# A change to a kernel

A Trainium2 kernel in raw Bass. Each change is traced through the code before it is run; then its result is given, and at the end why.

## The inputs

The reference program's inputs, by name, type and shape:

~~~text
L0_attn_a_x: float32 [1, 2048, 128]
L0_attn_a_W_qkv: float32 [128, 384]
L0_attn_a_q_scale: float32 [128]
L0_attn_a_k_scale: float32 [128]
L0_attn_a_W_out: float32 [128, 128]
L0_attn_b_key_w: float32 [128, 128]
L0_attn_b_key_b: float32 [128]
L0_attn_b_vq_w: float32 [256, 128]
L0_attn_b_out_w: float32 [128, 128]
L0_attn_b_out_b: float32 [128]
L0_ffn_W_r: float32 [128, 128]
L0_ffn_W_k: float32 [128, 128]
L0_ffn_W_v: float32 [128, 128]
L0_ffn_mu_r: float32 [128]
L0_ffn_mu_k: float32 [128]
L1_attn_a_Wq: float32 [128, 128]
L1_attn_a_Wk: float32 [128, 128]
L1_attn_a_Wv: float32 [128, 128]
L1_attn_a_Wo: float32 [128, 128]
L1_attn_a_gn_w: float32 [128]
L1_attn_a_gn_b: float32 [128]
L1_attn_b_Wq: float32 [128, 128]
L1_attn_b_Wk: float32 [128, 128]
L1_attn_b_Wv: float32 [128, 128]
L1_attn_b_Wo: float32 [128, 128]
L1_attn_b_gamma: float32 [128]
L1_attn_b_beta: float32 [128]
L1_attn_b_Wg1: float32 [128, 8]
L1_attn_b_Wg2: float32 [8, 128]
L1_ffn_gate_w: float32 [128, 8]
L1_ffn_w1: float32 [8, 128, 512]
L1_ffn_w2: float32 [8, 512, 128]
L1_ffn_w3: float32 [8, 128, 512]
~~~

## The kernel

This version passes the check below. Parts that the changes do not touch are left out, as marked.

~~~python
import concourse.bass as bass
from concourse import mybir
from contextlib import ExitStack
FP32 = mybir.dt.float32
BF16 = mybir.dt.bfloat16
FP16 = mybir.dt.float16
U32 = mybir.dt.uint32
ACT = mybir.ActivationFunctionType
ALU = mybir.AluOpType
AX = mybir.AxisListType
T = 2048
D = 128
H = 16
HD = D // H
P = 128
NT = T // P
CH = 512
NC = T // CH
TPC = CH // P
E = 8
F = 512
NF = F // P
TOP = 2
ST = TOP * NT + E - 1
PARTS = 3
PRODUCTS = [(0, 0), (1, 0), (2, 0), (0, 1), (1, 1), (0, 2)]
PAIRS = H // 2
# ... lines 28 to 31 left out
GH = 4
NG = H // GH
NEG = -1.0e30
MASKED = -1.0e38
C_IDENT = 0
C_PICK = C_IDENT + P
C_HEAD = C_PICK + HD * P
C_RET = C_HEAD + P
C_LT = C_RET + 1
C_RANK = C_LT + 1
C_QMASK = C_RANK + E
C_COUNT = C_QMASK + P
C_PART = C_COUNT + P
C_F32 = C_PART + 1
WEIGHTS = [("qkv", 3 * D), ("wout", D), ("wr", D), ("wk", D), ("wv", D), ("hk", D), ("hv", D), ("hq", D), ("ho", D),
           ("rq", D), ("rk", D), ("rv", D), ("ro", D), ("lq", D), ("lk", D), ("lv", D), ("lo", D), ("lg1", HD),
           ("gate", E)]
VECTORS = ["key_b", "mu_r", "mu_k", "gn_w", "gn_b", "gamma", "beta"]
LOADS = 1 + len(WEIGHTS) + len(VECTORS)
def build(nc, io):
    ctx = ExitStack()
    with ctx:
        def sb(name, shape, dt=FP32):
            return ctx.enter_context(nc.sbuf_tensor(name, shape, dt))
        stage_sems = []
        def sem(name):
            stage_sems.append(nc.alloc_semaphore(name=name))
            return stage_sems[-1]
        def end_stage():
            with nc.Block() as block:
                @block.gpsimd
                def _(pool):
                    nc.clear_and_free_semaphores(stage_sems)
            stage_sems.clear()
        x = sb("x", [P, NT, D])
        xn = sb("xn", [P, NT, D])
# ... lines 68 to 74 stand in the diff
        w["lg2"] = sb("w_lg2", [HD, D])
        vec = sb("vec", [P, len(VECTORS)])
        col = {name: vec[:, i:i + 1] for i, name in enumerate(VECTORS)}
        out_bias = sb("out_bias", [P, D])
        w1 = sb("w1", [P, E, F])
        w3 = sb("w3", [P, E, F])
        w2 = sb("w2", [P, E, NF, D])
        stats = sb("stats", [P, 2 * NT, 6])
        small = sb("small", [P, 10, 2 * NT])
        neghalf = sb("neghalf", [P, NT])
        arena = sb("arena", [P, 24 * 1024 + 8])
        ps = ctx.enter_context(nc.psum_tensor("ps", [P, 8, CH], FP32))
        ident = cst[:, C_IDENT:C_IDENT + P]
        pick = cst[:, C_PICK:C_PICK + HD * P].rearrange("p (e m) -> p e m", e=HD)
        head_mean = cst[:, C_HEAD:C_HEAD + P]
# ... lines 90 to 96 stand in the diff
        loaded = ctx.enter_context(nc.semaphore("loaded"))
        moe_loaded = ctx.enter_context(nc.semaphore("moe_loaded"))
        class Chain:
            def __init__(self, eng, s):
                self.eng, self.s, self.n = eng, s, 0
            def __call__(self, ins):
                self.n += 1
                ins.then_inc(self.s, 1)
                self.eng.wait_ge(self.s, self.n)
        class Norm:
            def __init__(self, name, src, dst, n, eps, banks=(0, 1)):
                self.src, self.dst, self.n, self.eps, self.banks = src, dst, n, eps, banks
                self.chain = sem(name + "_chain")
                self.var_ready = sem(name + "_var_ready")
                self.rstd_ready = sem(name + "_rstd_ready")
                self.normed = sem(name + "_normed")
                self.turned = sem(name + "_turned")
                self.out = sem(name + "_out")
            def vector(self, dve, after=lambda g: None):
                n = self.n
                link = Chain(dve, self.chain)
                st = stats[:, 0:n, :]
                me, se, mo, so = st[:, :, 1], st[:, :, 2], st[:, :, 4], st[:, :, 5]
                mean, diff, m2, sq, var = (small[:, i, 0:n] for i in range(5))
                nc.vector.tensor_tensor(mean, me, mo, ALU.add)
                nc.vector.tensor_tensor(diff, me, mo, ALU.subtract)
                link(nc.vector.tensor_tensor(m2, se, so, ALU.add))
                nc.vector.tensor_tensor(sq, diff, diff, ALU.mult)
                nc.vector.tensor_scalar(mean, mean, 0.5, None, ALU.mult)
                link(nc.vector.tensor_scalar(m2, m2, 1.0 / D, self.eps, ALU.mult, ALU.add))
                nc.vector.scalar_tensor_tensor(out=var, in0=sq, scalar=0.25, in1=m2, op0=ALU.mult,
                                               op1=ALU.add).then_inc(self.var_ready, 1)
                for g in range(n // 4):
                    dve.wait_ge(self.rstd_ready, g + 1)
# ... lines 131 to 141 left out
                for g in groups or range(self.n // 4):
                    pe.wait_ge(self.normed, g + 1)
                    if g >= 2:
                        pe.wait_ge(self.out, g - 1)
                    for i in range(4):
                        ins = nc.tensor.transpose(ps[:, self.banks[g % 2], i * P:(i + 1) * P],
                                                  self.dst[:, 4 * g + i, :], ident)
                    ins.then_inc(self.turned, 1)
            def scalar(self, act, groups=None):
                for g in groups or range(self.n // 4):
                    act.wait_ge(self.turned, g + 1)
                    nc.scalar.copy(xT[:, g * CH:(g + 1) * CH], ps[:, self.banks[g % 2], :]).then_inc(self.out, 1)
        def statistics(tiles, src):
            for t in tiles:
                ins = nc.vector.bn_stats(stats[:, t, :], src[:, t, :])
            return ins
        def x_statistics(dve, added, c):
            if c >= 0:
                dve.wait_ge(added, c + 1)
                statistics(range(c * TPC, (c + 1) * TPC), x)
        def attention_order(STEPS, UNIT, u0, MAXIMA, m0):
            NS, NU, NM = len(STEPS), len(UNIT), len(MAXIMA)
            LATENCY, SWITCH, MASK = 0.17, 0.06, 0.12
            plan = []
            pe, dve, act, slots = 0.0, 0.0, 0.0, 0
            row, slot, whole = [0.0, 0.0], [0.0, 0.0], False
            given, su, sj, pv, tm, tv = 0, 0, 0, 0, 0, 0
            exp_end, pv_end, split_end, set_end, o_end = [], [], [], [], []
            def product(side, columns, diagonal):
                nonlocal pe
                start = max(pe, row[side])
                pe = start + 0.01
                row[side] = start + columns / 2400 + 0.005 + MASK * diagonal
            while pv < NU or tv < NS:
# ... lines 176 to 182 stand in the diff
                    can["turn values"] = (max(free, o_end[tv]), pe + 1.0)
                if su < NU and UNIT[su][0] < len(set_end) and su - pv < 2:
                    n = GH * su + sj
# ... lines 186 to 192 stand in the diff
                ready = [w for w in can if can[w][0] <= pe]
                what = min(ready, key=lambda w: can[w][1]) if ready else min(can, key=lambda w: can[w])
                pe = max(pe, can[what][0])
                if what in ("max", "scores") and whole:
                    pe += SWITCH
                    row, whole = [pe, pe], False
                if what in ("turn max", "turn values", "values") and not whole:
                    pe, whole = max(pe, *row) + SWITCH, True
                if what == "max":
                    k, t, n, kc, width = MAXIMA[given]
                    for side in (0, 1):
                        product(side, width, kc == STEPS[k][1])
                    dve = max(dve, max(row) + LATENCY) + 0.166 + 0.0019 * width
                    slot[slots % 2] = dve + 0.06
                    plan.append((what, given))
                    given += 1
                    if given == m0[k + 1]:
                        dve += 0.25
                        split_end.append(dve + 1.7)
                if what == "turn max":
                    pe += 0.12
                    dve = max(dve, pe + LATENCY) + 0.2
                    slot[slots % 2] = dve + 0.06
                    set_end.append(dve + 2.6)
                    plan.append((what, tm))
                    tm += 1
                if what == "turn values":
                    pe += 1.0
                    dve = max(dve, pe + LATENCY) + 0.6
                    slot[slots % 2] = dve + 0.06
                    plan.append((what, tv))
                    tv += 1
                if what in ("max", "turn max", "turn values"):
# ... lines 226 to 232 stand in the diff
                    act = start + 0.227 + 0.00075 * (CH - off)
                    exp_end.append(act)
                    plan.append((what, su, sj))
                    sj += 1
                    if sj == GH:
                        su, sj = su + 1, 0
                if what == "values":
                    k, _, off = UNIT[pv]
                    pe += (CH - off) / 500 + 0.02
                    pv_end.append(pe + 0.2)
                    plan.append((what, pv))
                    pv += 1
                    if pv == u0[k + 1]:
                        act = max(act, pe + LATENCY) + 0.5
                        o_end.append(act + 0.06)
            return plan
        def softmax_attention():
            QK = PAIRS * T // 2
            Qs, Ks = (arena[:, i * QK:(i + 1) * QK].bitcast(FP16).rearrange("p (n t) -> p n t", n=PAIRS) for i in (0, 1))
            at = 2 * QK
            parts = arena[:, at:at + 3 * 2 * CH].bitcast(FP16).rearrange("p (b s r t) -> p b s r t", b=2, s=2, r=PARTS)
            at += 3 * 2 * CH
            probs = arena[:, at:at + 2 * GH * CH].rearrange("p (b j q) -> p b j q", b=2, j=GH)
            rest = arena[:, at:at + 2 * 2 * CH].rearrange("p (b s t) -> p b s t", b=2, s=2)
            at += 2 * GH * CH
            osb = arena[:, at:at + 2 * CH].rearrange("p (b q) -> p b q", b=2)
            vg = [big[:].rearrange("p e f -> p (e f)").rearrange("p (t h m) -> p t h m", t=NT // 2, h=H) for big in (w1, w3)]
            qk = w2[:].rearrange("p e f d -> p (e f d)").rearrange("p (c s t d) -> p c s t d", c=NC, s=2, t=TPC)
            ctxt = xn
            with ExitStack() as mem:
                def own(name, shape, dt=FP32):
                    return mem.enter_context(nc.sbuf_tensor(name, shape, dt))
                rec = own("rec", [P, 2, TPC, GH])
                mpart = own("mpart", [P, GH, TPC, NC])
                negmax = own("negmax", [P, 2, GH, TPC])
                mwide = own("mwide", [P, GH, P // GH], FP16)
                mparts = mwide[:, :, 0:PARTS * TPC].rearrange("p j (r t) -> p j r t", r=PARTS)
                mrow = own("mrow", [P, P], FP16)
                ident16 = own("ident16", [P, P], FP16)
                srow = own("srow", [P, 2, D])
                scol = own("scol", [P, 2])
                smax = own("smax", [P, 2])
                srec = own("srec", [P, 2])
                spread = own("spread", [P, 2])
# ... lines 277 to 283 stand in the diff
                tables_loaded = sem("a_tables_loaded")
                scales_loaded = sem("a_scales_loaded")
                extra_loaded = sem("a_extra_loaded")
                link_sem = sem("a_link")
                x_var = sem("a_x_var")
                x_rstd = sem("a_x_rstd")
                x_bias = sem("a_x_bias")
                x_normed = sem("a_x_normed")
                x_turned = sem("a_x_turned")
                x_out = sem("a_x_out")
                projected = sem("a_projected")
                qk_out = sem("a_qk_out")
                v_out = sem("a_v_out")
                qk_var = sem("a_qk_var")
                qk_rstd = sem("a_qk_rstd")
                qk_normed = sem("a_qk_normed")
                qk_turned = sem("a_qk_turned")
                scaled = sem("a_scaled")
                high = sem("a_high")
                rest_ready = sem("a_rest_ready")
                mid = sem("a_mid")
                low = sem("a_low")
                stored = [sem(f"a_stored{c}") for c in range(NC)]
                stacked = [sem(f"a_stacked{c}") for c in range(NC)]
                def small_x(i, c):
                    return small[:, i, c * TPC:(c + 1) * TPC]
                with nc.Block() as block:
                    @block.sync
                    def _(sp):
                        for c in range(NC):
                            sp.dma_start(x[:, c * TPC:(c + 1) * TPC, :],
                                         io["x"].rearrange("a (t p) d -> p (a t) d", p=P)[:, c * TPC:(c + 1) * TPC, :]).then_inc(x_loaded[c], 16)
                            if c == 0:
                                sp.dma_start(cst[:], io["cst"]).then_inc(tables_loaded, 16)
                                sp.dma_start(w["qkv"][:], io["qkv"]).then_inc(qkv_loaded, 16)
                        sp.dma_start(masks32[:], io["masks"]).then_inc(masks_loaded, 16)
                        for i, name in enumerate(("q_scale", "k_scale")):
                            sp.dma_start(srow[:, i, :], io[name].rearrange("(a n) -> a n", a=1).to_broadcast([P, D])).then_inc(scales_loaded, 16)
                            sp.dma_start(scol[:, i:i + 1], io[name].rearrange("(n a) -> n a", a=1)).then_inc(scales_loaded, 16)
                        for i, stack_of in enumerate((Qs, Ks)):
                            for side in (0, 1):
                                row = 64 * side + MROW
# ... lines 326 to 330 left out
                        for i, name in enumerate(VECTORS):
                            sp.dma_start(vec[:, i:i + 1], io[name].rearrange("(n a) -> n a", a=1)).then_inc(loaded, 16)
                        def store(c):
                            row = PAIRS * CH
                            for s in (0, 1):
                                r = 0
                                for n in (3, 2, 1):
                                    for side in (0, 1):
                                        half = slice(side * P // 2, (side + 1) * P // 2)
# ... lines 340 to 343 left out
                                        sp.dma_start(bass.AP(tensor=stacks[s].tensor, offset=((c * 2 + side) * MROW + r * HD) * row,
                                                             ap=[[CH, P // 2], [HD * row, n], [1, CH]]), src).then_inc(stored[c], 16)
                                    r += n
                        def stack(c):
                            sp.wait_ge(stored[c], 16 * 12)
                            for side in (0, 1):
                                for dst, src in ((Qs, stacks[0]), (Ks, stacks[1])):
                                    sp.dma_start(dst[64 * side:64 * side + MROW, :, c * CH:(c + 1) * CH],
                                                 src[c, side].rearrange("r (n t) -> r n t", n=PAIRS)).then_inc(stacked[c], 16)
# ... lines 353 to 359 left out
                    def _(pool):
# ... lines 361 to 376 left out
                        for half in vg:
                            nc.gpsimd.memset(half[:, :, :, HD:HD + 1], 1.0)
                            nc.gpsimd.memset(half[:, :, :, HD + 1:P // GH], 0.0)
                    @block.vector
                    def _(dve):
# ... lines 382 to 425 left out
                        def scales():
                            dve.wait_ge(scales_loaded, 64)
                            link(nc.vector.scalar_tensor_tensor(out=srow[:], in0=srow[:], scalar=-1.0, in1=srow[:], op0=ALU.mult, op1=ALU.max))
                            link(nc.vector.tensor_reduce(out=smax[:], in_=srow[:], axis=AX.X, op=ALU.max))
# ... lines 430 to 442 left out
                        nc.vector.tensor_copy(cstb[:], masks32[:])
# ... lines 444 to 539 left out
                        x_normalise(1)
                        take_qkv(0)
                        take_x(1)
                        x_normalise(2)
                        take_qkv(1)
                        take_x(2)
                        x_normalise(3)
                        take_high(0)
                        take_qkv(2)
                        take_x(3)
                        take_mid(0)
                        take_high(1)
                        take_qkv(3)
                        take_mid(1)
                        take_high(2)
                        take_mid(2)
                        take_high(3)
                        take_mid(3)
                STEPS = [(g, c) for c in range(NC) for g in (0, 1)] + [(g, c) for c in reversed(range(NC)) for g in (2, 3)]
                NS = len(STEPS)
                UNIT = [(k, kt, max(0, (kt - c * TPC) * P)) for k, (_, c) in enumerate(STEPS) for kt in range(TPC * (c + 1))]
                u0 = [next(u for u, unit in enumerate(UNIT) if unit[0] == k) for k in range(NS)] + [len(UNIT)]
                MAXIMA = [(k, t, n, kc, CH if kc < c else (t + 1) * P) for k, (_, c) in enumerate(STEPS)
                          for t in range(TPC) for n in (0, 1) for kc in range(c + 1)]
                m0 = [next(m for m, item in enumerate(MAXIMA) if item[0] == k) for k in range(NS)] + [len(MAXIMA)]
                PLAN = attention_order(STEPS, UNIT, u0, MAXIMA, m0)
                RING = {(p[0], p[1]): m for m, p in enumerate(p for p in PLAN if p[0] in ("max", "turn max", "turn values"))}
                ring_ready = sem("a_ring_ready")
                ring_read = sem("a_ring_read")
                max_made = sem("a_max_made")
                max_link = sem("a_max_link")
                max_split = sem("a_max_split")
                max_set = sem("a_max_set")
                st_ready = sem("a_st_ready")
                exp_done = sem("a_exp_done")
# ... lines 575 to 580 stand in the diff
                    def _(sp):
                        for k, (g, c) in enumerate(STEPS):
                            sp.wait_ge(ring_read, RING["turn max", k] + 1)
                            for j in range(GH):
                                row = 64 * (j % 2) + MROW
                                sp.dma_start(Qs[row:row + PARTS, 2 * g + j // 2, c * CH:(c + 1) * CH],
                                             mrow[j * P // GH:j * P // GH + PARTS * TPC, :]).then_inc(max_set, 16)
                            sp.wait_ge(max_set, 16 * GH * (k + 1))
                    @block.gpsimd
                    def _(pool):
                        n = 0
                        def link(ins):
                            nonlocal n
# ... lines 594 to 600 stand in the diff
                                pool.wait_ge(ring_ready, RING["turn max", k - 1] + 1)
                            link(nc.gpsimd.tensor_scalar(m, m, 1.0 / ONE, None, ALU.mult))
                            link(nc.gpsimd.tensor_copy(mparts[:, :, 0, :], m))
# ... lines 604 to 609 stand in the diff
                            if what not in ("max", "turn max", "turn values"):
                                continue
                            m = RING[what, n]
                            bank = RB + 2 * (m % 2)
                            dve.wait_ge(ring_ready, m + 1)
                            if what == "max":
                                k, t, pl, kc, width = MAXIMA[n]
                                nc.vector.tensor_reduce(out=mpart[:, 2 * pl:2 * pl + 2, t, kc], in_=ps[:, bank:bank + 2, 0:width],
                                                        axis=AX.X, op=ALU.max).then_inc(ring_read, 1)
                                if n + 1 == m0[k + 1]:
                                    dve.wait_ge(ring_read, m + 1)
                                    if k >= 1:
                                        dve.wait_ge(max_split, k)
                                    nc.vector.tensor_reduce(out=negmax[:, 0], in_=mpart[:, :, :, 0:kc + 1],
                                                            axis=AX.X, op=ALU.max, negate=True).then_inc(max_made, 1)
                                    dve.wait_ge(max_made, k + 1)
                            if what == "turn max":
                                if n >= 1:
                                    dve.wait_ge(max_set, 16 * GH * n)
                                nc.vector.tensor_copy(mrow[:], ps[:, bank, 0:P // 2].bitcast(FP16)).then_inc(ring_read, 1)
                            if what == "turn values":
                                g, c = STEPS[n]
                                o = ps[:, bank, :].rearrange("p (t j m) -> p t j m", t=TPC, j=GH)
                                nc.vector.reciprocal(rec[:, n % 2], o[:, :, :, HD]).then_inc(keep_link, 1)
                                dve.wait_ge(keep_link, n + 1)
                                nc.vector.tensor_tensor(
                                    ctxt[:, c * TPC:(c + 1) * TPC, g * GH * HD:(g + 1) * GH * HD].rearrange("p t (j d) -> p t j d", j=GH),
                                    o[:, :, :, 0:HD],
                                    rec[:, n % 2].rearrange("p t (j a) -> p t j a", a=1).to_broadcast([P, TPC, GH, HD]),
                                    ALU.mult).then_inc(ring_read, 1)
                    @block.tensor
                    def _(pe):
                        def free_slot(what, n):
                            m = RING[what, n]
                            if m >= 2:
                                pe.wait_ge(ring_read, m - 1)
# ... lines 646 to 654 stand in the diff
                            k, t, pl, kc, width = MAXIMA[n]
                            g, c = STEPS[k]
                            if n == m0[k]:
                                pe.wait_ge(stacked[c], 64)
                            bank = free_slot("max", n)
                            for side in (0, 1):
                                ins = nc.tensor.matmul(ps[:, bank + side, 0:width],
                                                       rows(Qs, side, 2 * g + pl, (c * TPC + t) * P, (c * TPC + t + 1) * P),
# ... lines 663 to 669 stand in the diff
                            g, c = STEPS[k]
                            n = GH * u + j
                            if kt == 0 and j == 0:
# ... lines 673 to 688 stand in the diff
                                ins = nc.tensor.matmul(ps[32 * j:32 * j + 32, O, off:CH], vg[kt // (NT // 2)][:, kt % (NT // 2), g * GH + j, :],
                                                       probs[:, u % 2, j, off:CH], start=kt == 0, stop=u + 1 == u0[k + 1])
                            ins.then_inc(pv_done, 1)
                        for what, n, *j in PLAN:
                            if what == "max":
                                scores_for_max(n)
                            if what == "scores":
                                scores(n, j[0])
                            if what == "values":
                                values(n)
                            if what == "turn max":
                                pe.wait_ge(max_split, n + 1)
                                bank = free_slot(what, n)
                                nc.tensor.transpose(ps[:, bank, 0:P // 2].bitcast(FP16),
                                                    mwide[:].rearrange("p j m -> p (j m)"), ident16[:]).then_inc(ring_ready, 1)
                            if what == "turn values":
                                pe.wait_ge(o_out, n + 1)
                                bank = free_slot(what, n)
                                for t in range(TPC):
                                    ins = nc.tensor.transpose(ps[:, bank, t * P:(t + 1) * P], osb[:, n % 2, t * P:(t + 1) * P], ident)
                                ins.then_inc(ring_ready, 1)
                    @block.scalar
                    def _(act):
                        for what, n, *j in PLAN:
                            if what == "scores":
                                k, kt, off = UNIT[n]
                                if n >= 2 and j[0] == 0:
                                    act.wait_ge(pv_done, n - 1)
                                act.wait_ge(st_ready, GH * n + j[0] + 1)
                                nc.scalar.activation(probs[:, n % 2, j[0], off:CH], ps[:, (GH * n + j[0]) % ST, off:CH],
                                                     ACT.Exp, scale=exp_scale[:, 0:1]).then_inc(exp_done, 1)
                            if what == "values":
                                k = UNIT[n][0]
                                if n + 1 == u0[k + 1]:
                                    act.wait_ge(pv_done, n + 1)
                                    if k >= 2:
                                        act.wait_ge(ring_ready, RING["turn values", k - 2] + 1)
                                    nc.scalar.copy(osb[:, k % 2, :], ps[:, O, :]).then_inc(o_out, 1)
                project_out("a_out", ctxt, w["wout"], None)
        def project_out(name, src, weight, source_norm):
            turned = sem(name + "_turned")
            copied = sem(name + "_copied")
            product = sem(name + "_product")
            added = sem(name + "_added")
            with nc.Block() as block:
# ... lines 734 to 739 left out
                def _(pe):
                    def turn(g):
# ... lines 742 to 746 left out
                    turn(0)
                    turn(1)
                    for g in range(NC):
# ... lines 750 to 755 left out
                        ins.then_inc(product, 1)
                        if g + 2 < NC:
                            turn(g + 2)
# ... lines 759 to 764 left out
                def _(dve):
                    for g in range(NC):
                        x_statistics(dve, added, g - 1)
                        dve.wait_ge(product, g + 1)
# ... lines 769 to 855 left out
        def linear_attention(name, kind):
            wq, wk, wv = {"gated": ("hq", "hk", "hv"), "retention": ("rq", "rk", "rv"), "lightning": ("lq", "lk", "lv")}[kind]
            at = [0]
            def take(words):
                at[0] += words
                return arena[:, at[0] - words:at[0]]
# ... lines 862 to 908 left out
            with nc.Block() as block:
# ... lines 910 to 939 left out
                def _(dve):
                    norm.vector(dve)
                    def update(n):
                        if n in by_dma:
                            m = by_dma.index(n)
                            dve.wait_ge(v_loaded[m % VB], 16 * (m // VB + 1))
                            v_in = vd[:, m % VB, :]
                        elif kind == "lightning":
                            m = by_pe.index(n)
                            dve.wait_ge(v_out, m + 1)
                            v_in = vs[:, m % 2, :]
                        else:
                            m = by_pe.index(n)
# ... lines 953 to 987 left out
                def _(act):
# ... lines 989 to 1013 left out
                    for n in range(NC * HD):
                        c, e = n // HD, n % HD
                        if kind == "lightning" and n in by_pe:
                            m = by_pe.index(n)
# ... lines 1018 to 1040 left out
                def _(pe):
                    def project_kq(c):
                        o = slice(c * CH, (c + 1) * CH)
                        pe.wait_ge(norm.out, c + 1)
                        for j, weight in enumerate((wk, wq)):
# ... lines 1046 to 1066 left out
                    for n in range(NC * HD):
                        c, e = n // HD, n % HD
                        if n in by_pe:
                            m = by_pe.index(n)
# ... lines 1071 to 1099 left out
                def _(sp):
# ... lines 1101 to 1104 left out
                    for c in range(1, NC):
# ... lines 1106 to 1108 left out
                        for n in (n for n in by_dma if n // HD == c):
                            m = by_dma.index(n)
# ... lines 1111 to 1118 left out
        def retention_out(name, y, z):
# ... lines 1120 to 1131 left out
            product = sem(name + "_gn_product")
            added = sem(name + "_gn_added")
            with nc.Block() as block:
                @block.vector
                def _(dve):
# ... lines 1137 to 1150 left out
                    for c in range(NC):
                        x_statistics(dve, added, c - 1)
                        dve.wait_ge(product, c + 1)
# ... lines 1154 to 1167 left out
                def _(pe):
# ... lines 1169 to 1172 left out
                    for c in range(NC):
# ... lines 1174 to 1179 left out
                        ins.then_inc(product, 1)
        def lightning_out(name, y, gate):
# ... lines 1182 to 1184 left out
            product = sem(name + "_product")
            added = sem(name + "_added")
            with nc.Block() as block:
                @block.vector
                def _(dve):
# ... lines 1190 to 1194 left out
                    for c in range(NC):
                        x_statistics(dve, added, c - 1)
                        dve.wait_ge(product, c + 1)
# ... lines 1198 to 1214 left out
                def _(pe):
                    norm.tensor(pe)
                    for c in range(NC):
# ... lines 1218 to 1223 left out
                        ins.then_inc(product, 1)
        def experts(name, token_rows, result_rows, last):
            at = [0]
            def take(words):
                at[0] += words
                return arena[:, at[0] - words:at[0]]
# ... lines 1230 to 1237 left out
            passed = take(ST * E).rearrange("p (s e) -> p s e", e=E)
            expert_f = take(ST)
            expert_of = take(ST).bitcast(U32)
# ... lines 1241 to 1245 left out
            hit = take(KT * ST // 2).bitcast(BF16).rearrange("p (n s) -> p n s", n=KT)
            who = take(KT * ST).bitcast(BF16).rearrange("p (n h s) -> p n h s", n=KT, h=2)
            holder, second, taken, spare_row, fill = (take(ST) for _ in range(5))
            gather_row, result_row = take(ST).bitcast(U32), take(ST).bitcast(U32)
            row_up = take(1)
            xs = take(ST * D).rearrange("p (s c) -> p s c", c=D)
# ... lines 1252 to 1275 left out
            with nc.Block() as block:
                @block.vector
                def _(dve):
# ... lines 1279 to 1281 left out
                    nc.vector.tensor_scalar(spare_row, count[:, 0:ST], float(P), row_number, ALU.mult, ALU.add)
# ... lines 1283 to 1292 left out
                    def first_max(src, m, onehot):
                        link(nc.vector.tensor_reduce(out=m[:, :, 0], in_=src, axis=AX.X, op=ALU.max))
                        link(nc.vector.tensor_tensor(eq, src, wide(m), ALU.is_equal))
                        link(nc.vector.tensor_tensor(eq, eq, per_expert(rank), ALU.mult))
                        link(nc.vector.tensor_reduce(out=mx[:, :, 0], in_=eq, axis=AX.X, op=ALU.max))
                        link(nc.vector.tensor_tensor(onehot, eq, wide(mx), ALU.is_equal))
                    def multiplier(k, src, m, s):
# ... lines 1300 to 1302 left out
                        link(nc.vector.scalar_tensor_tensor(out=msk, in0=msk, scalar=0.02, in1=t0, op0=ALU.mult, op1=ALU.is_ge))
# ... lines 1304 to 1306 left out
                        link(nc.vector.tensor_reduce(out=s[:, :, 0], in_=ex, axis=AX.X, op=ALU.add))
# ... lines 1308 to 1325 left out
                    link(nc.vector.tensor_reduce(out=tiles, in_=over, axis=AX.X, op=ALU.add))
# ... lines 1327 to 1333 left out
                    link(nc.vector.tensor_reduce(out=spot[:, 0, :], in_=t0, axis=AX.X, op=ALU.add))
                    link(nc.vector.tensor_tensor(t0, oh2, place, ALU.mult))
                    link(nc.vector.tensor_reduce(out=spot[:, 1, :], in_=t0, axis=AX.X, op=ALU.add))
# ... lines 1337 to 1345 left out
                    link(nc.vector.tensor_tensor(hit, same_for_all(count[:, 0:ST], KT), per_token(tile_of, KT, ST), ALU.is_equal))
                    nc.vector.tensor_scalar(who[:, :, 1, :], hit, row_up, None, ALU.mult)
                    nc.vector.scalar_tensor_tensor(out=who[:, :, 0, :], in0=per_token(count[:, 0:KT], KT, ST), scalar=float(P), in1=hit,
# ... lines 1349 to 1354 left out
                    link(nc.vector.tensor_tensor(passed, count[:, 0:ST].rearrange("p (s a) -> p s a", a=1).to_broadcast([P, ST, E]),
                                                 tiles_upto.rearrange("p (a e) -> p a e", a=1).to_broadcast([P, ST, E]), ALU.is_ge))
                    link(nc.vector.tensor_reduce(out=expert_f, in_=passed, axis=AX.X, op=ALU.add))
                    nc.vector.tensor_scalar(expert_of, expert_f, float(E - 1), None, ALU.min).then_inc(expert_known, 1)
                    dve.wait_ge(holders_found, 1)
                    link(nc.vector.tensor_reduce(out=holder, in_=ps[:, 6, 0:2 * ST].rearrange("p (h s) -> p s h", h=2), axis=AX.X, op=ALU.add))
# ... lines 1361 to 1372 left out
                    for i in range(ST + 2):
                        if i + 1 < ST:
                            take_turned(i + 1)
                        if i < ST:
# ... lines 1377 to 1403 left out
                def _(pool):
# ... lines 1405 to 1408 left out
                    def gather(s):
                        nc.gpsimd.indirect_dma_start(
                            out=xs[:, s, :], out_offset=None, in_=token_rows,
                            in_offset=bass.IndirectOffsetOnAxis(ap=gather_row[:, s:s + 1], axis=0)).then_inc(gathered[s % AHEAD], 16)
# ... lines 1413 to 1417 left out
                    for s in range(ST):
                        pool.wait_ge(y_ready, s + 1)
                        nc.gpsimd.indirect_dma_start(
                            out=result_rows, out_offset=bass.IndirectOffsetOnAxis(ap=result_row[:, s:s + 1], axis=0),
                            in_=y[:, s % YB, :], in_offset=None).then_inc(y_stored[s % YB], 16)
                        if s + AHEAD < ST:
                            gather(s + AHEAD)
                @block.sync
                def _(sp):
# ... lines 1427 to 1430 left out
                    for b in range(YB):
                        sp.wait_ge(y_stored[b], 16 * len(range(b, ST, YB)))
# ... lines 1433 to 1444 left out
                def _(act):
                    norm.scalar(act)
                    for i in range(ST + 1):
                        if i < ST:
# ... lines 1449 to 1468 left out
                def _(pe):
# ... lines 1470 to 1484 left out
                    for n in range(KT):
                        if n % (KT // 4) == 0:
                            pe.wait_ge(seats_ready, n // (KT // 4) + 1)
                        ins = nc.tensor.matmul(ps[:, 6, 0:2 * ST], seats[:, n, :], who[:, n].rearrange("p h s -> p (h s)"),
# ... lines 1489 to 1500 left out
                    for i in range(ST + 2):
                        if i < ST:
# ... lines 1503 to 1510 left out
                        if 0 <= s < ST:
# ... lines 1512 to 1517 left out
                        if i + 1 < ST:
# ... lines 1519 to 1521 left out
                            pe.wait_ge(hidT_ready, s + 1)
                            if s >= 1:
                                pe.wait_ge(y_ready, s)
                            for f in range(NF):
                                ins = nc.tensor.matmul(ps[:, 7, 0:D], hidT[:, s % 2, f, :], w2[:, expert[s], f, :],
                                                       start=f == 0, stop=f == NF - 1)
                            ins.then_inc(down_ready, 1)
        softmax_attention()
        channel_mix("f0")
        linear_attention("g", "gated")
        channel_mix("f1")
        end_stage()
        linear_attention("r", "retention")
        experts("m0", tokens[0], results[0], last=False)
        linear_attention("l", "lightning")
        end_stage()
        experts("m1", tokens[1], results[1], last=True)
def constants():
    import numpy as np
    c = np.zeros((P, C_F32), np.float32)
    c[:, C_IDENT:C_IDENT + P] = np.eye(P)
    ch = np.arange(P)
    for e in range(HD):
        c[ch, C_PICK + e * P + ch // HD * HD + e] = 1.0
    c[:, C_HEAD:C_HEAD + P] = (ch[:, None] // HD == ch[None, :] // HD) / HD
    h = ch // HD
    c[:, C_RET] = 1.0 - 2.0 ** (-5.0 - h * (8.0 / H))
    start = 2.0 ** (-2.0 ** (-(np.log2(H) - 3)))
    slope = np.array([start * start ** i for i in range(H)], np.float32) * np.float32(1.0 + 1e-05)
    c[:, C_LT] = np.exp(-slope.astype(np.float64))[h]
    c[:, C_RANK:C_RANK + E] = E - np.arange(E)
    c[:, C_QMASK:C_QMASK + P] = np.where(ch[None, :] > ch[:, None], MASKED, 0.0)
    c[:, C_COUNT:C_PART] = np.arange(C_PART - C_COUNT)
    c[:, C_PART] = ch
    return c
# ... lines 1557 to 1574 stand in the diff
    from concourse.bass_utils import run_bass_kernel_spmd
    a = {k: np.asarray(v) for k, v in inputs.items()}
    vq = a["L0_attn_b_vq_w"]
    turned = np.array([(2 * pair + side) * HD + d for side in range(2) for d in range(HD) for pair in range(PAIRS)])
    order = np.concatenate([turned, D + turned, np.arange(2 * D, 3 * D)])
    extra = np.zeros((2, PARTS, PAIRS * T), np.float16)
    extra[1] = ONE
    given = {
        "x": a["L0_attn_a_x"], "cst": constants(), "extra": extra, "masks": mask_tables(),
        "qkv": a["L0_attn_a_W_qkv"][:, order], "wout": a["L0_attn_a_W_out"],
        "wr": a["L0_ffn_W_r"].T, "wk": a["L0_ffn_W_k"].T, "wv": a["L0_ffn_W_v"].T,
        "hk": a["L0_attn_b_key_w"].T, "hv": vq[:D].T, "hq": vq[D:].T, "ho": a["L0_attn_b_out_w"].T,
        "rq": a["L1_attn_a_Wq"].T, "rk": a["L1_attn_a_Wk"].T, "rv": a["L1_attn_a_Wv"].T, "ro": a["L1_attn_a_Wo"].T,
        "lq": a["L1_attn_b_Wq"], "lk": a["L1_attn_b_Wk"], "lv": a["L1_attn_b_Wv"], "lo": a["L1_attn_b_Wo"],
        "lg1": a["L1_attn_b_Wg1"], "lg2": a["L1_attn_b_Wg2"], "gate": a["L1_ffn_gate_w"],
        "out_b": a["L0_attn_b_out_b"], "w1": a["L1_ffn_w1"], "w2": a["L1_ffn_w2"], "w3": a["L1_ffn_w3"],
        "q_scale": a["L0_attn_a_q_scale"][turned], "k_scale": a["L0_attn_a_k_scale"][turned], "key_b": a["L0_attn_b_key_b"],
        "mu_r": a["L0_ffn_mu_r"], "mu_k": a["L0_ffn_mu_k"], "gn_w": a["L1_attn_a_gn_w"], "gn_b": a["L1_attn_a_gn_b"],
        "gamma": a["L1_attn_b_gamma"], "beta": a["L1_attn_b_beta"],
    }
    nc = bacc.Bacc("TRN2", target_bir_lowering=False, num_devices=1)
    arrays, io = {}, {}
    for name, v in given.items():
        v = np.ascontiguousarray(v)
        arrays["in_" + name] = v
        io[name] = nc.dram_tensor("in_" + name, v.shape, mybir.dt.from_np(v.dtype), kind="ExternalInput").ap()
    io["out"] = nc.dram_tensor("out_x", (1, T, D), FP32, kind="ExternalOutput").ap()
    build(nc, io)
    r = run_bass_kernel_spmd(nc, [arrays], core_ids=[0])
    return r.results[0]["out_x"]
~~~

## The check

Each version is built for the chip and then run in the instruction-level simulator with its race detector on. The run must end, and the outputs must be finite and agree with the reference within bounds. A version can fail by a data race, a semaphore race, a deadlock, NaN or inf, wrong values, a read of memory that it has not written, or a refusal by the build. The simulator fills memory that was never written with NaN and refuses most reads of bytes that still belong to an earlier tile.

## Change 1, to the kernel above

~~~diff
--- before.py
+++ after.py
@@ -68,7 +68,7 @@
         xt = sb("xt", [P, 1 + T])
         xT = xt[:, 1:1 + T]
         cst = sb("cst", [P, C_F32])
-        cstb = sb("cstb", [P, 5 * P], BF16)
+        cstb = sb("cstb", [P, 320], BF16)
         w = {}
         for name, width in WEIGHTS:
             w[name] = sb("w_" + name, [P, width])
@@ -90,7 +90,7 @@
         rank = cst[:, C_RANK:C_RANK + E]
         count = cst[:, C_COUNT:C_PART]
         row_number = cst[:, C_PART:C_PART + 1]
-        masks = [(cstb[:, 320 * i:320 * i + P], cstb[:, 320 * i + P:320 * i + 2 * P], cstb[:, 320 * i + 2 * P:320 * (i + 1)]) for i in (0, 1)]
+        left, right, table = cstb[:, 0:P], cstb[:, P:2 * P], cstb[:, 2 * P:320]
         stacks = [nc.dram_tensor(name, [NC, 2, MROW, PAIRS * CH], FP16, kind="Internal").ap() for name in ("q_stack", "k_stack")]
         tokens = [nc.dram_tensor(f"tokens{i}", [T, D], FP32, kind="Internal").ap() for i in range(2)]
         results = [nc.dram_tensor(f"results{i}", [(TOP * NT + ST) * P, D], FP32, kind="Internal").ap() for i in range(2)]
@@ -176,7 +176,7 @@
                 can = {}
                 free = slot[slots % 2]
                 if given < NM and MAXIMA[given][0] <= tm + 1:
-                    can["max"] = (free, dve - 0.72)
+                    can["max"] = (free, dve - 0.4)
                 if tm < len(split_end):
                     can["turn max"] = (max(free, split_end[tm]), -1e9)
                 if tv < len(o_end):
@@ -186,7 +186,7 @@
                     can["scores"] = (max(set_end[UNIT[su][0]], exp_end[n - 3] + 0.06 if n >= 3 else 0.0), act - 1.37)
                 if pv < NU and len(exp_end) >= GH * (pv + 1) and tv >= UNIT[pv][0] - 1:
                     k = UNIT[pv][0]
-                    at = exp_end[GH * pv + GH - 1] + 0.06
+                    at = exp_end[GH * pv + GH - 1] + (1.2 if UNIT[pv][1] >= STEPS[k][1] * TPC else 0.06)
                     if pv == u0[k] and k >= 1:
                         at = max(at, o_end[k - 1])
                     can["values"] = (at, act + 0.6 * (GH * (pv + 2) - len(exp_end)) - 1.7)
@@ -226,7 +226,7 @@
                     slots += 1
                 if what == "scores":
                     k, kt, off = UNIT[su]
-                    product(sj % 2, CH - off, kt >= STEPS[k][1] * TPC)
+                    product(sj % 2, CH - off, False)
                     start = max(act, row[sj % 2] + LATENCY)
                     if sj == 0 and su >= 2:
                         start = max(start, pv_end[su - 2])
@@ -277,7 +277,7 @@
                 exp_scale = own("exp_scale", [P, 1])
                 qsmall = own("qsmall", [P, 7, NC, 2 * TPC])
                 xstats = own("xstats", [P, NT, 6])
-                masks32 = own("masks32", [P, 5 * P])
+                masks32 = own("masks32", [P, 320])
                 x_loaded = [sem(f"x_loaded{c}") for c in range(NC)]
                 masks_loaded = sem("a_masks_loaded")
                 qkv_loaded = sem("a_qkv_loaded")
@@ -575,6 +575,8 @@
                 pv_done = sem("a_pv_done")
                 o_out = sem("a_o_out")
                 keep_link = sem("a_keep_link")
+                future_cut = sem("a_future_cut")
+                CUT = [u for u, (k, kt, _) in enumerate(UNIT) if kt >= STEPS[k][1] * TPC]
                 ST, O, RB = 3, 3, 4
                 with nc.Block() as block:
                     @block.sync
@@ -594,7 +596,13 @@
                             n += 1
                             ins.then_inc(max_link, 1)
                             pool.wait_ge(max_link, n)
-                        for k in range(NS):
+                        def cut_future(u):
+                            off = UNIT[u][2]
+                            pool.wait_ge(exp_done, GH * (u + 1))
+                            some = probs[:, u % 2, :, off:off + P]
+                            nc.gpsimd.affine_select(some, some, [[0, GH], [1, P]], ALU.is_ge, zero, base=0,
+                                                    channel_multiplier=-1).then_inc(future_cut, 1)
+                        def split_maxima(k):
                             m, r1 = negmax[:, 0], negmax[:, 1]
                             pool.wait_ge(max_made, k + 1)
                             if k >= 1:
@@ -604,6 +612,12 @@
                             link(nc.gpsimd.tensor_tensor(r1, m, mparts[:, :, 0, :], ALU.subtract))
                             link(nc.gpsimd.tensor_copy(mparts[:, :, 1, :], r1))
                             nc.gpsimd.tensor_tensor(mparts[:, :, 2, :], r1, mparts[:, :, 1, :], ALU.subtract).then_inc(max_split, 1)
+                        zero = nc.gpsimd.to_reg(0.0)
+                        for what, n, *_ in PLAN:
+                            if what == "values" and n in CUT:
+                                cut_future(n)
+                            if what == "turn max":
+                                split_maxima(n)
                     @block.vector
                     def _(dve):
                         for what, n, *_ in PLAN:
@@ -646,9 +660,8 @@
                             return RB + 2 * (m % 2)
                         def rows(stack, side, pair, a, z):
                             return stack[64 * side:64 * side + KROWS, pair, a:z]
-                        def add_mask(which, side, out):
+                        def add_mask(side, out):
                             half = slice(64 * side, 64 * side + 64)
-                            left, right, table = masks[which]
                             nc.tensor.matmul(out[:, 0:64], left[half], table[half], start=False, stop=False)
                             return nc.tensor.matmul(out[:, 64:P], right[half], table[half], start=False, stop=True)
                         def scores_for_max(n):
@@ -663,7 +676,7 @@
                                                        rows(Ks, side, 2 * g + pl, kc * CH, kc * CH + width), start=True, stop=kc < c)
                             if kc == c:
                                 for side in (0, 1):
-                                    ins = add_mask(0, side, ps[:, bank + side, width - P:width])
+                                    ins = add_mask(side, ps[:, bank + side, width - P:width])
                             ins.then_inc(ring_ready, 1)
                         def scores(u, j):
                             k, kt, off = UNIT[u]
@@ -673,16 +686,15 @@
                                 pe.wait_ge(max_set, 16 * GH * (k + 1))
                             if n >= ST:
                                 pe.wait_ge(exp_done, n - ST + 1)
-                            diagonal = kt >= c * TPC
-                            ins = nc.tensor.matmul(ps[:, n % ST, off:CH], rows(Ks, j % 2, 2 * g + j // 2, kt * P, (kt + 1) * P),
-                                                   rows(Qs, j % 2, 2 * g + j // 2, c * CH + off, (c + 1) * CH), start=True, stop=not diagonal)
-                            if diagonal:
-                                ins = add_mask(1, j % 2, ps[:, n % ST, off:off + P])
-                            ins.then_inc(st_ready, 1)
+                            nc.tensor.matmul(ps[:, n % ST, off:CH], rows(Ks, j % 2, 2 * g + j // 2, kt * P, (kt + 1) * P),
+                                             rows(Qs, j % 2, 2 * g + j // 2, c * CH + off, (c + 1) * CH), start=True,
+                                             stop=True).then_inc(st_ready, 1)
                         def values(u):
                             k, kt, off = UNIT[u]
                             g, c = STEPS[k]
                             pe.wait_ge(exp_done, GH * (u + 1))
+                            if u in CUT:
+                                pe.wait_ge(future_cut, CUT.index(u) + 1)
                             if kt == 0 and k >= 1:
                                 pe.wait_ge(o_out, k)
                             for j in range(GH):
@@ -1557,18 +1569,13 @@
 def mask_tables():
     import numpy as np
     n = np.arange(64)
-    m = np.zeros((2, 64, 320), np.float32)
-    m[0, n[:63], n[:63]] = 1.0
-    m[0, n[:63], P + 64 + n[:63]] = 1.0
-    m[0, 63, P:P + 64] = 1.0
-    m[0, :, 2 * P:] = np.where(n[None, :] > n[:, None], MASKED, 0.0)
-    m[0, 63, 2 * P:] = MASKED
-    m[1, n[1:], n[1:]] = 1.0
-    m[1, 0, 64:P] = 1.0
-    m[1, n[1:], P + 64 + n[1:]] = 1.0
-    m[1, :, 2 * P:] = np.where(n[:, None] > n[None, :], MASKED, 0.0)
-    m[1, 0, 2 * P:] = MASKED
-    return np.tile(np.concatenate([m[0], m[1]], axis=1), (2, 1))
+    m = np.zeros((64, 320), np.float32)
+    m[n[:63], n[:63]] = 1.0
+    m[n[:63], P + 64 + n[:63]] = 1.0
+    m[63, P:P + 64] = 1.0
+    m[:, 2 * P:] = np.where(n[None, :] > n[:, None], MASKED, 0.0)
+    m[63, 2 * P:] = MASKED
+    return np.tile(m, (2, 1))
 def kernel(**inputs):
     import numpy as np
     import concourse.bacc as bacc
~~~

### Trace

1. The diff, hunk by hunk.
   - `cstb` shrinks from 640 to 320 columns, BF16.
   - `masks` (two triples) becomes one triple `left, right, table` over columns 0:128, 128:256, 256:320.
   - Planner: the key of "max" moves from `dve - 0.72` to `dve - 0.4`; "values" is ready 1.2 after the last exp for diagonal units; "scores" drops the mask cost.
   - `masks32` shrinks to 320 columns.
   - New semaphore `future_cut`; new list `CUT` of diagonal units.
   - GpSimd: the loop over `k` becomes a walk of `PLAN` with `cut_future(u)` (in place on `probs[:, u % 2, :, off:off + P]`) and `split_maxima(k)`; new register `zero`.
   - TensorE: `add_mask` loses `which`; `scores` loses its mask matmuls and closes its group with `stop=True`; `values` waits for `future_cut` on diagonal units.
   - `mask_tables` returns one table, 64 by 320, tiled to 128.

2. Table shapes. `np.tile(m, (2, 1))` with m of [64, 320] gives [128, 320]. `masks32` is [P, 320], so `sp.dma_start(masks32[:], io["masks"])` matches, and `nc.vector.tensor_copy(cstb[:], masks32[:])` copies 320 to 320. The old triple 0 used columns 0:128, 128:256, 256:320, the same as `left, right, table` now. The values are those of old `m[0]`, and `add_mask(side, ...)` serves only `scores_for_max`, which used `which` 0. Every byte read by `left[half]` is written by the copy. SBUF shrinks by 640 + 1280 bytes per partition.

3. Does the cut keep the right elements? `probs` holds keys on partitions and queries along the free axis, since the scores matmul has the key rows as its stationary operand and the query rows as its moving one. For unit (k, kt), `off = (kt - c*TPC)*P`, so columns off:off+128 are queries of token tile kt and partitions are keys of tile kt. Pattern `[[0, GH], [1, P]]` with multiplier -1 gives query minus key, and `is_ge` keeps query >= key: the causal triangle, diagonal included. The fill is 0. For kt = c*TPC+1, off = 128 and columns 0:128 are never read, since both exp and `values` use `off:CH`. The view has shape [128, 4, 128], matching the pattern's 4 by 128. It lies in SBUF and FP32, so GpSimd's lack of a PSUM port is not touched.

4. Can the uncut exp overflow? Future scores now enter `ACT.Exp` with a maximum taken over past keys only; `negmax` still comes from masked maxima. The exponent can be positive. Query 0's maximum is one score, and a future one can exceed it. With normalised q and k over 8 channels per head and a scale, differences of tens are plausible, while infinity in fp32 needs about 88. The exact `exp_scale` lines are left out. Any such value sits only where query < key within the diagonal block, which is exactly the region set to 0. Off-diagonal columns in a diagonal unit (queries past off+128) are all later than the keys. The sum column of `vg` therefore sees only kept terms.

5. Is the cut ordered after its writers? GpSimd waits `exp_done >= GH*(u+1)`; ScalarE increments once per (u, j) in plan order, so for u = 0 the wait is 4, meaning all four heads. ScalarE is strict FIFO and the increment is attached to the activation. The next writer of that slot is unit u+2, gated by `act.wait_ge(pv_done, n - 1)` with n = u+2, that is pv_done >= u+1. That needs `values(u)`, which waited for `future_cut`. So GpSimd's write precedes the overwrite, and TensorE's read follows the write.

6. Do the counts of `future_cut` match? Units reach "values" in ascending `pv`, and GpSimd walks the same plan, so the i-th cut is CUT[i]. Step 0 has c = 0, units 0..3 all diagonal: waits 1, 2, 3, 4. Step 2 with c = 1 has kt 0..7, of which 4..7 are cut. The last step is (3, 0), whose four units are diagonal; with 16 steps the last wait is 64. One engine increments, so no foreign increment can meet a wait.

7. Does the reordered GpSimd stream hang? `cut_future(n)` now stands ahead of any later `split_maxima`. It needs the scores of unit n, earlier in the plan, and their exps, which need `values(n-2)`, earlier too (`su - pv < 2`). `split_maxima(k)` needs `max_made` k+1, from the last maximum of step k, earlier because `split_end` is appended there. It also needs `ring_ready` of turn max k-1, earlier as well.

8. One wait can point forward. VectorE on the last maximum of step k waits `max_split >= k`, that is split k-1, now placed at "turn max" k-1. The condition `MAXIMA[given][0] <= tm + 1` lets step k's maxima be planned before turn max k-1. If the last of them were, VectorE would stall until GpSimd passes any cuts before that turn. Does that close a cycle? Those cuts need scores of steps already set, TensorE and ScalarE only. TensorE would block on VectorE only after filling two ring slots past that maximum, and step k+1 maxima are not allowed then, so only several turn values could do it. Also step k has at least 8 maxima of 0.4 or more of modelled vector time, while turn max is ready about 1.7 after the split begins and carries key -1e9, so it is picked well before the eighth. The cycle is not reachable on this plan.

9. Planner liveness: only modelled times and keys changed, every candidate's gating condition stands, and the fallback `min(can, ...)` always picks something. RING is derived from the plan, so slot parity follows it.

10. PSUM: `scores` writes bank n % 3 with `start=True, stop=True`; the wait `exp_done >= n - ST + 1` still guards reuse. The removed mask matmuls carried no wait, and the increment moves to the only matmul, so st_ready still counts one per (u, j).

11. GpSimd neighbours: after a cut, `split_maxima` touches `negmax` and `mparts`, disjoint from `probs`. Each cut reads and writes the same partitions on one core, so the warning about Q7 cores reading partitions of other cores does not bite. `zero` is made before the first `cut_future` call. Whether the positional form of `affine_select` accepts a register fill is not stated by the Trainium skill; the shape of the call is consistent.

12. Forecast. The riskiest new access is the in-place cut of `probs`, closed by `pool.wait_ge(exp_done, GH * (u + 1))` before it and `pe.wait_ge(future_cut, CUT.index(u) + 1)` after it. The remaining doubts are the builder's view of the register fill and the size of uncut exponents. No fault was found, so a pass is expected.

Verdict before the run: it passes the check (chance of passing: 84 in 100).

### Result

The version failed with a data race.

~~~text
RaceCondition: Single-core race (core 0)
READ(negmax) without proper synchronization with prior op WRITE(negmax) which is Pool instruction #34, but this READ is only synchronized with Pool instructions through #32.
Prior Instruction I-781 :  PL TensorScalarPtr wait:S[a_ring_ready]>=14 out=[dt.float32@negmax_set:[[32, 128], [1, 16]]] in=[dt.float32@negmax_set:[[32, 128], [1, 16]], 0.000030517578125] op0=AluOpType.mult reverse0=False op1=AluOpType.bypass reverse1=False apply_transpose=False is_tensor_scalar_addr=False is_scalar_tensor_tensor=False is_tensor_tensor_scan=False negate_second_output=False  update:S[a_max_link]++1
Current Instruction I-783 :  PL TensorCopy wait:S[a_max_link]>=2 out=[dt.float16@mwide_set:[[128, 128], [32, 4], [1, 4]]] in=[dt.float32@negmax_set:[[32, 128], [1, 16]]]  update:S[a_max_link]++1
~~~

## Trying a fix

The message says that GpSimd's TensorCopy I-783 reads `negmax` after waiting only for `a_max_link` 2, so it is ordered through Pool instruction #32, while TensorScalarPtr I-781, Pool #34, writes it. `link` counts its waits in `n`, declared `nonlocal`. The new `for what, n, *_ in PLAN:` stands in the same function and binds that same `n`. Each `split_maxima` makes four links, so the first of k = 1 raises the semaphore to 5 and should wait for 5. The loop has set `n` to 1, so the wait is for 2, met since k = 0. That loop line, which replaced `for k in range(NS):`, set the fault off. The repair must leave the counter to `link` alone; renaming the loop variable does so for every step. VectorE's similar loop has no such counter.

~~~diff
--- before.py
+++ after.py
@@ -614,9 +614,9 @@
                             nc.gpsimd.tensor_tensor(mparts[:, :, 2, :], r1, mparts[:, :, 1, :], ALU.subtract).then_inc(max_split, 1)
                         zero = nc.gpsimd.to_reg(0.0)
-                        for what, n, *_ in PLAN:
-                            if what == "values" and n in CUT:
-                                cut_future(n)
+                        for what, item, *_ in PLAN:
+                            if what == "values" and item in CUT:
+                                cut_future(item)
                             if what == "turn max":
-                                split_maxima(n)
+                                split_maxima(item)
                     @block.vector
                     def _(dve):
~~~

With `item` as loop variable, `n` grows only in `link`, so the waits run 1 to 64 over 16 steps and each names its own increment. The same patch closes the later steps' too-low waits and would-be too-high ones. No semaphore, space or instruction is added. What remains is what the race may have hidden: the uncut exponents, the in-place `affine_select`, and VectorE's wait on `max_split` now placed behind cuts. None shows a fault in the code, so a pass is likely. Chance of passing: 91 in 100.

The patched version passed the check.

The patched version passed, so the run bears out the renamed loop variable and showed no second fault in the uncut exponents or the in-place cut; it was not run on a chip. The patch cures the fault and gives up nothing of the change. The forecast's "would-be too-high ones" is false: link j of step k waited for k + j where 4k + j was needed, so no wait was too high. The try is also wrong that the wait for 2 gives the order through #32: the second link of k = 0 is followed by three more compute instructions of that step before #34, so it is #30 at the latest, and the order up to #32 comes from other waits.

## Why change 1 failed

The rule that decides the case is the message's: a read must be synchronised through the write before it, here by a wait for the count that this write's own increment brings. Before the change, the loop was `for k in range(NS)`, which left `n` to `link` alone.

Chip: unclear. Both operands start at partition 0, so each core reads only the share that it wrote itself; the hazard that the Trainium skill's GPSIMD page describes is a read of a different core's writes.

The trace in hindsight. No step visited `link`. Steps 6, 7 and 8 counted `future_cut`, `max_made`, `ring_ready` and `max_split`, and never `max_link`. Step 7 treated `split_maxima` as an unchanged body moved to a new place, and step 11 looked at its buffers but not at its waits. The unchecked assumption was that a wait helper keeps its count when the loop around it is rewritten.

The printed lines showed otherwise: `nonlocal n` stands just above the hunk, and the new loop header is in the same function. Running k = 1 by hand would have exposed the wait.

Step 8 rested on modelled times, not a computed plan; the patched version's run ended with the same plan. Steps 2, 3, 5 and 6 recount correctly.

To carry over. When a change binds names, by a loop or an assignment, inside a function whose wait helper keeps its count in a `nonlocal` variable, compare the new names with that variable and recompute the helper's wait values for the second trip.
